# A change to a kernel

A Trainium2 kernel in Tile. Each change is traced through the code before it is run; then its result is given, and at the end why.

## The inputs

From the reference program:

~~~python
kernel_name = 'mk_adj_resnorm_d2_adj_128_413832'
def setup_inputs(seed: int = 0):
    np.random.seed(seed)
    _w = jnp.asarray
    def _rec_inputs():
        import jax
        import jax.numpy as jnp
        _gk = jax.random.key(seed)
        x = -0.0005207 + 1.001 * jax.random.normal(jax.random.fold_in(_gk, 1), (16, 1024, 128), jnp.float32)
        _a = jax.random.bernoulli(jax.random.fold_in(_gk, 2), 0.015625, (16, 1024, 1024))
        _a = jnp.logical_or(_a, jnp.swapaxes(_a, -1, -2))
        _a = jnp.logical_or(_a, jnp.eye(1024, dtype=bool))
        _af = _a.astype(jnp.float32)
        adj = _af
        return x, adj
    x, adj = _rec_inputs()
    def _L0_gnn_setup():
        import jax, jax.numpy as jnp
        import numpy as np
        B, N, D = (16, 1024, 128)
        key = jax.random.key(seed)
        ks = jax.random.split(key, 12)
        x = jax.random.normal(ks[0], (B, N, D), dtype=jnp.float32)
        adj = jax.random.randint(ks[1], (B, N, N), 0, 2).astype(jnp.float32)
        Ww = jax.random.normal(ks[2], (D, D), dtype=jnp.float32) * 0.05
        Wb = jax.random.normal(ks[3], (D,), dtype=jnp.float32) * 0.05
        A = jax.random.normal(ks[4], (D, D), dtype=jnp.float32) * 0.05
        wi_u = jax.random.normal(ks[5], (D,), dtype=jnp.float32) * 0.05
        wi_x = jax.random.normal(ks[6], (D,), dtype=jnp.float32) * 0.05
        wf_u = jax.random.normal(ks[7], (D,), dtype=jnp.float32) * 0.05
        wf_x = jax.random.normal(ks[8], (D,), dtype=jnp.float32) * 0.05
        wo_u = jax.random.normal(ks[9], (D,), dtype=jnp.float32) * 0.05
        wo_x = jax.random.normal(ks[10], (D,), dtype=jnp.float32) * 0.05
        return {'x': x, 'adj': adj, 'Ww': Ww, 'Wb': Wb, 'A': A, 'wi_u': wi_u, 'wi_x': wi_x, 'wf_u': wf_u, 'wf_x': wf_x, 'wo_u': wo_u, 'wo_x': wo_x}
    _L0_gnn_all = _L0_gnn_setup()
    _L0_gnn_in = {k: v for k, v in _L0_gnn_all.items() if k in ('Ww', 'Wb', 'A', 'wi_u', 'wi_x', 'wf_u', 'wf_x', 'wo_u', 'wo_x', )}
    del _L0_gnn_all
    def _L1_gnn_setup():
        import jax, jax.numpy as jnp
        import numpy as np
        B, N, F, D, H = (16, 1024, 128, 128, 4)
        key = jax.random.key(seed)
        k1, k2, k3, k4, k5 = jax.random.split(key, 5)
        s = 1.0 / np.sqrt(F)
        return {'X': jax.random.normal(k1, (B, N, F), dtype=jnp.float32), 'A': jax.random.uniform(k2, (B, N, N), dtype=jnp.float32), 'conv_w': jax.random.normal(k3, (H, F, D), dtype=jnp.float32) * s, 'conv_b': jax.random.normal(k4, (H, D), dtype=jnp.float32) * s, 'attn_w': jax.random.normal(k5, (H, D, D), dtype=jnp.float32) * s}
    _L1_gnn_all = _L1_gnn_setup()
    _L1_gnn_in = {k: v for k, v in _L1_gnn_all.items() if k in ('conv_w', 'conv_b', 'attn_w', )}
    del _L1_gnn_all
    return {
        "x": x,
        "adj": adj,
        "L0_gnn_Ww": _L0_gnn_in["Ww"],
        "L0_gnn_Wb": _L0_gnn_in["Wb"],
        "L0_gnn_A": _L0_gnn_in["A"],
        "L0_gnn_wi_u": _L0_gnn_in["wi_u"],
        "L0_gnn_wi_x": _L0_gnn_in["wi_x"],
        "L0_gnn_wf_u": _L0_gnn_in["wf_u"],
        "L0_gnn_wf_x": _L0_gnn_in["wf_x"],
        "L0_gnn_wo_u": _L0_gnn_in["wo_u"],
        "L0_gnn_wo_x": _L0_gnn_in["wo_x"],
        "L1_gnn_conv_w": _L1_gnn_in["conv_w"],
        "L1_gnn_conv_b": _L1_gnn_in["conv_b"],
        "L1_gnn_attn_w": _L1_gnn_in["attn_w"],
    }
~~~

## The kernel

This version passes the check below.

~~~python
from collections import deque
from contextlib import ExitStack
import concourse.bass as bass
import concourse.tile as tile
from concourse import mybir
from concourse.bass import ts
from concourse.masks import make_identity
from concourse._compat import with_exitstack
F32 = mybir.dt.float32
AF = mybir.ActivationFunctionType
ALU = mybir.AluOpType
AX = mybir.AxisListType
PSUM = bass.MemoryType.PSUM
P = 128
EPS = 1e-5
@with_exitstack
def two_layer_adjacency_kernel(
    ctx: ExitStack,
    tc: tile.TileContext,
    x: bass.AP,
    xT: bass.AP,
    adjT: bass.AP,
    Ww: bass.AP,
    Wb: bass.AP,
    A: bass.AP,
    wi_u: bass.AP,
    wi_x: bass.AP,
    wf_u: bass.AP,
    wf_x: bass.AP,
    wo_u: bass.AP,
    wo_x: bass.AP,
    conv_w: bass.AP,
    conv_b: bass.AP,
    attn_w: bass.AP,
    out: bass.AP,
):
    nc = tc.nc
    B, N, D = x.shape
    H = conv_w.shape[0]
    assert D == P and N % 512 == 0
    NB = N // P
    NH = N // 512
    BH = NB // NH
    consts = ctx.enter_context(tc.tile_pool(name="consts", bufs=1))
    adjp = ctx.enter_context(tc.tile_pool(name="adjp", bufs=2 * NB))
    sb = ctx.enter_context(tc.tile_pool(name="sb", bufs=2))
    ps_sc = ctx.enter_context(tc.tile_pool(name="ps_sc", bufs=4, space=PSUM))
    dram = ctx.enter_context(tc.tile_pool(name="dram", bufs=2, space=bass.MemoryType.DRAM))
    ps_acc = ctx.enter_context(tc.tile_pool(name="ps_acc", bufs=1, space=PSUM))
    ctx.enter_context(tc.manual_schedule())
    def small(name):
        return ps_sc.tile([P, 512], F32, tag="sc", name=name)
    ident = consts.tile([P, P], F32, name="ident")
    make_identity(nc, ident)
    mhalf = consts.tile([P, NB], F32, name="mhalf")
    nc.gpsimd.memset(mhalf, -0.5)
    a_in = consts.tile([P, P], F32, name="a_in")
    nc.sync.dma_start(a_in, A)
    ww_in = consts.tile([P, P], F32, name="ww_in")
    nc.sync.dma_start(ww_in, Ww)
    wb_col = consts.tile([P, 1], F32, name="wb_col")
    nc.sync.dma_start(wb_col, Wb.rearrange("(d o) -> d o", o=1))
    G = D + 4
    KG = 512 // G
    GROUPS = [range(k, min(k + KG, NB)) for k in range(0, NB, KG)]
    wwT_g = consts.tile([P, G], F32, name="wwT_g")
    ident_g = consts.tile([P, D + 3], F32, name="ident_g")
    wwT = wwT_g[:, :D]
    nc.gpsimd.tensor_copy(ident_g[:, :D], ident)
    wb_row = consts.tile([P, G], F32, name="wb_row")
    nc.gpsimd.memset(wb_row[:, D:G], 0.0)
    gate_u, gate_x = ident_g[:, D : D + 3], wwT_g[:, D : D + 3]
    for t, ws in ((gate_x, (wi_x, wf_x, wo_x)), (gate_u, (wi_u, wf_u, wo_u))):
        for g, w in enumerate(ws):
            nc.scalar.dma_start(t[:, g : g + 1], w.rearrange("(d o) -> d o", o=1))
        if t is gate_x:
            nc.scalar.dma_start(wb_row[:, :D], Wb.partition_broadcast(P))
    def load_late_weights():
        nc.sync.dma_start(cw_in[0:1], conv_b.rearrange("(o h) d -> o h d", o=1))
        nc.sync.dma_start(cw_in[1:P], conv_w[:, 0 : D - 1, :].rearrange("h f d -> f h d"))
        nc.sync.dma_start(cw_last, conv_w[:, D - 1 : D, :].rearrange("h f d -> f h d"))
        nc.sync.dma_start(aw, attn_w.rearrange("h i j -> i h j"))
    cw_in = sb.tile([P, H, D], F32, tag="s1", name="cw_in", bufs=4)
    cw_last = consts.tile([1, H, D], F32, name="cw_last")
    but_first = consts.tile([1, P], F32, name="but_first")
    nc.gpsimd.memset(but_first, 1.0)
    nc.gpsimd.memset(but_first[:, 0:1], 0.0)
    aw = sb.tile([P, H, D], F32, tag="s1", name="aw", bufs=4)
    cw = consts.tile([P, H, D], F32, name="cw")
    cwT = sb.tile([P, H, P], F32, tag="s1", name="cwT", bufs=4)
    caT = sb.tile([P, H, P], F32, tag="s1", name="caT", bufs=4)
    ms = consts.tile([P, H, P], F32, name="ms")
    a_sym = consts.tile([P, P], F32, name="a_sym")
    s_ww = consts.tile([P, P], F32, name="s_ww")
    q_w = consts.tile([P, P], F32, name="q_w")
    c_col = consts.tile([P, 1], F32, name="c_col")
    sb_col = consts.tile([P, 1], F32, name="sb_col")
    b_wide = consts.tile([P, P], F32, name="b_wide")
    pw = small("pw")
    nc.tensor.transpose(pw[:, :P], a_in, ident)
    nc.tensor.transpose(pw[:, P : 2 * P], ww_in, ident)
    nc.vector.tensor_add(a_sym, pw[:, :P], a_in)
    nc.vector.tensor_copy(b_wide, wb_col.to_broadcast([P, P]))
    pw2 = small("pw2")
    nc.tensor.matmul(pw2[:, :P], a_sym, ww_in, start=True, stop=True)
    nc.tensor.matmul(pw2[:, P : P + 1], a_sym, wb_col, start=True, stop=True)
    nc.vector.tensor_copy(s_ww, pw2[:, :P])
    nc.vector.tensor_copy(sb_col, pw2[:, P : P + 1])
    nc.scalar.copy(wwT, pw[:, P : 2 * P])
    pw3 = small("pw3")
    nc.tensor.matmul(pw3[:, :P], s_ww, ww_in, start=True, stop=True)
    nc.tensor.matmul(pw3[:, P : P + 1], s_ww, wb_col, start=True, stop=True)
    nc.tensor.matmul(pw3[:, P + 1 : P + 2], b_wide, sb_col, start=True, stop=True)
    nc.vector.tensor_copy(q_w, pw3[:, :P])
    nc.vector.tensor_copy(c_col, pw3[:, P : P + 1])
    nc.vector.tensor_copy(wwT_g[:, G - 1 : G], pw3[:, P : P + 1])
    nc.vector.tensor_copy(wb_row[:, G - 1 : G], pw3[:, P + 1 : P + 2])
    def join_weights():
        pt = small("p_last")
        nc.tensor.matmul(pt, but_first, cw_last.rearrange("o h d -> o (h d)"), start=True, stop=True)
        nc.vector.tensor_sub(
            cw.rearrange("p h d -> p (h d)"), cw_in.rearrange("p h d -> p (h d)"), pt
        )
        yield
        pt = small("p_cwT")
        for hd in range(H):
            nc.tensor.transpose(pt[:, ts(hd, P)], cw[:, hd, :], ident)
        nc.scalar.copy(cwT.rearrange("p h f -> p (h f)"), pt)
        yield
        pt = small("p_caT")
        for hd in range(H):
            nc.tensor.matmul(pt[:, ts(hd, P)], aw[:, hd, :], cwT[:, hd, :], start=True, stop=True)
        nc.scalar.copy(caT.rearrange("p h f -> p (h f)"), pt)
        yield
        pt = small("p_m")
        for hd in range(H):
            nc.tensor.matmul(pt[:, ts(hd, P)], caT[:, hd, :], cwT[:, hd, :], start=True, stop=True)
        nc.scalar.copy(ms.rearrange("p h f -> p (h f)"), pt)
    pending = deque()
    DELAY = 2
    def push(back):
        pending.append(back)
        if len(pending) > DELAY:
            pending.popleft()()
    def layernorm(t, dst, name):
        st = sb.tile([P, NB, nc.vector.BN_STATS_DIM], F32, tag="st", name=f"st_{name}")
        mv = sb.tile([P, NB, 2], F32, tag="mv", name=f"mv_{name}")
        for k in range(NB):
            nc.vector.bn_stats(st[:, k, :], t[:, k, :])
        for k in range(NB):
            nc.vector.bn_aggr(mv[:, k, :], st[:, k, :])
        rs = sb.tile([P, NB], F32, tag="rs", name=f"rs_{name}")
        nc.vector.tensor_scalar_add(rs, mv[:, :, 1], EPS)
        nc.gpsimd.tensor_tensor(rs, rs, mhalf, ALU.pow)
        yield
        for k in range(NB):
            nc.vector.tensor_scalar(
                dst[:, k, :], t[:, k, :], mv[:, k, 0:1], rs[:, k : k + 1],
                ALU.subtract, ALU.mult,
            )
    def project_T(dst, w, src, bias, name):
        for q in range(NH):
            ps = small(f"pT_{name}_{q}")
            nc.tensor.matmul(ps, w, src[:, ts(q, 512)], start=True, stop=True)
            if bias is None:
                nc.scalar.copy(dst[:, ts(q, 512)], ps)
            else:
                nc.scalar.activation(dst[:, ts(q, 512)], ps, AF.Identity, bias=bias)
    def project_rows(dst, w, src, bias_row, name):
        for q in range(NH):
            ps = small(f"pR_{name}_{q}")
            psv = ps.rearrange("p (k d) -> p k d", d=D)
            for k in range(BH):
                nc.tensor.matmul(psv[:, k, :], src[:, ts(q * BH + k, P)], w, start=True, stop=True)
            nc.vector.tensor_add(
                dst[:, q * BH : (q + 1) * BH, :], psv,
                bias_row.unsqueeze(1).to_broadcast([P, BH, D]),
            )
    Q = 32
    def turn(dst, src, name):
        t = sb.tile([P, N], F32, tag="turn", name=f"turn_{name}", bufs=1)
        nc.vector.transpose(t.rearrange("p (k d) -> p k d", d=P), src)
        d = dram.tile([P, N], F32, tag="turn", name=f"dram_{name}")
        nc.sync.dma_start(d, t)
        dv = d.rearrange("(a i) (k c j) -> c i k a j", i=Q, c=P // Q, j=Q)
        for c in range(P // Q):
            nc.sync.dma_start(
                dst[ts(c, Q)].rearrange("i (k a j) -> i k a j", a=P // Q, j=Q), dv[c]
            )
    adj_t, x_t, x1_t = {}, {}, {}
    def layer0(b):
        xTb = sb.tile([P, N], F32, tag="xT", name=f"xT_{b}")
        nc.sync.dma_start(xTb, xT[b])
        adj_t[b] = []
        for j in range(NB):
            t = adjp.tile([P, N], F32, tag="adj", name=f"adj_{b}_{j}")
            nc.sync.dma_start(t, adjT[b, ts(j, P), :])
            adj_t[b].append(t)
        xb = sb.tile([P, NB, D], F32, tag="x", name=f"x_{b}", bufs=1)
        nc.sync.dma_start(xb, x[b].rearrange("(k p) d -> p k d", p=P))
        if b == 0:
            load_late_weights()
        qT = sb.tile([P, N], F32, tag="qT0", name=f"qT0_{b}", bufs=1)
        h = sb.tile([P, NB, G], F32, tag="h0", name=f"h0_{b}", bufs=1)
        project_T(qT, q_w, xTb, c_col, f"q0_{b}")
        yield
        for ks in GROUPS:
            ps = small(f"pR_h0_{b}_{ks[0]}")[:, : len(ks) * G].rearrange("p (k d) -> p k d", d=G)
            for i, k in enumerate(ks):
                nc.tensor.matmul(ps[:, i, :], xTb[:, ts(k, P)], wwT_g, start=True, stop=True)
            nc.vector.tensor_add(
                h[:, ks[0] : ks[-1] + 1, :], ps,
                wb_row.unsqueeze(1).to_broadcast([P, len(ks), G]),
            )
        yield
        acc = ps_acc.tile([P, N], F32, tag="acc0", name=f"acc0_{b}")
        held, raw, scored = {}, {}, {}
        def score(j):
            raw[j] = sb.tile([P, N - j * P], F32, tag=f"raw{j}", name=f"raw_{b}_{j}", bufs=1)
            scored[j] = []
            for q in range(NH):
                ps = ps_sc.tile([P, 512], F32, tag="sc", name=f"sc0_{b}_{j}_{q}")
                turned = min(max(j - q * BH, 0), BH)
                for i in range(turned):
                    k = q * BH + i
                    nc.tensor.transpose(ps[:, ts(i, P)], raw[k][:, ts(j - k, P)], ident)
                lo, at = q * 512 + turned * P, (q + 1) * 512
                scored[j].append((q * 512, lo, ps[:, : turned * P]))
                if lo < at:
                    new = raw[j][:, lo - j * P : at - j * P]
                    nc.tensor.matmul(
                        ps[:, turned * P :], qT[:, ts(j, P)], xTb[:, lo:at], start=True, stop=True
                    )
                    nc.scalar.activation(
                        new, ps[:, turned * P :], AF.Identity, bias=h[:, j, G - 1 : G]
                    )
                    scored[j].append((lo, at, new))
        def front(j):
            s = sb.tile([P, N], F32, tag="s0", name=f"s0_{b}_{j}", bufs=3)
            for at0, at1, e in scored.pop(j):
                if at0 < at1:
                    nc.vector.scalar_tensor_tensor(
                        s[:, at0:at1], adj_t[b][j][:, at0:at1], 0.0, e,
                        op0=ALU.is_gt, op1=ALU.mult,
                    )
            nmax = sb.tile([P, 1], F32, tag="nmax", name=f"nmax_{b}_{j}", bufs=4)
            nc.vector.tensor_reduce(nmax, s, AX.X, ALU.max, negate=True)
            z = sb.tile([P, 1], F32, tag="z", name=f"z_{b}_{j}", bufs=4)
            nc.scalar.activation(s, s, AF.Exp, bias=nmax, accum_out=z)
            if b:
                nc.gpsimd.tensor_mul(s, s, adj_t[b][j])
            held[j] = s, z
        def middle(j):
            s, z = held[j]
            if not b:
                nc.vector.tensor_mul(s, s, adj_t[b][j])
            rz = sb.tile([P, 1], F32, tag="rz", name=f"rz_{b}_{j}", bufs=4)
            nc.vector.reciprocal(rz, z)
            hz = sb.tile([P, D], F32, tag="hz", name=f"hz_{b}_{j}", bufs=4)
            nc.scalar.mul(hz, h[:, j, :D], rz)
            held[j] = s, hz
        def back(j):
            s, hz = held.pop(j)
            for q in range(NH):
                nc.tensor.matmul(
                    acc[:, ts(q, 512)], hz, s[:, ts(q, 512)],
                    start=(j == 0), stop=(j == NB - 1),
                )
        ahead = 0 if b else 1
        for j in range(ahead + 1):
            score(j)
        front(0)
        yield
        for j in range(NB):
            if j + 1 < NB:
                if j + 1 + ahead < NB:
                    score(j + 1 + ahead)
                front(j + 1)
                yield
            middle(j)
            if j:
                back(j - 1)
            yield
        back(NB - 1)
        hpT = sb.tile([P, N], F32, tag="qT0", name=f"hpT_{b}", bufs=1)
        for q in range(NH):
            nc.scalar.activation(hpT[:, ts(q, 512)], acc[:, ts(q, 512)], AF.Relu)
        yield
        hp = sb.tile([P, NB, D + 3], F32, tag="hp", name=f"hp_{b}", bufs=1)
        for ks in GROUPS:
            pt = small(f"pt0_{b}_{ks[0]}")[:, : len(ks) * (D + 3)]
            pt = pt.rearrange("p (k d) -> p k d", d=D + 3)
            for i, k in enumerate(ks):
                nc.tensor.matmul(pt[:, i, :], hpT[:, ts(k, P)], ident_g, start=True, stop=True)
            nc.scalar.copy(hp[:, ks[0] : ks[-1] + 1, :], pt)
            if ks is GROUPS[-2]:
                yield
        gate = sb.tile([P, NB, 3], F32, tag="gate", name=f"gate_{b}")
        gflat = gate.rearrange("p k g -> p (k g)")
        nc.vector.tensor_add(gate, hp[:, :, D : D + 3], h[:, :, D : D + 3])
        nc.scalar.activation(gflat, gflat, AF.Exp, scale=-1.0)
        nc.vector.tensor_scalar_add(gflat, gflat, 1.0)
        nc.vector.reciprocal(gflat, gflat)
        u = sb.tile([P, NB, D], F32, tag="u", name=f"u0_{b}", bufs=1)
        nc.gpsimd.tensor_mul(u, xb, gate[:, :, 1:2].to_broadcast([P, NB, D]))
        yield
        for q in range(NH):
            for i in range(BH):
                k = q * BH + i
                nc.vector.scalar_tensor_tensor(
                    u[:, k, :], hp[:, k, :D], gate[:, k, 0:1], u[:, k, :],
                    op0=ALU.mult, op1=ALU.add,
                )
            nc.scalar.activation(
                u[:, q * BH : (q + 1) * BH, :], u[:, q * BH : (q + 1) * BH, :], AF.Tanh
            )
        yield
        for k in range(NB):
            nc.vector.scalar_tensor_tensor(
                u[:, k, :], u[:, k, :], gate[:, k, 2:3], xb[:, k, :], op0=ALU.mult, op1=ALU.add
            )
        x1 = sb.tile([P, NB, D + 1], F32, tag="x1", name=f"x1_{b}")
        nc.gpsimd.memset(x1[:, :, 0:1], 1.0)
        yield from layernorm(u, x1[:, :, 1 : D + 1], f"0_{b}")
        x1_t[b] = x1
    x1T_t, h1_t, u_t = {}, {}, {}
    def turn_x1(b):
        if b:
            x1T_t[b] = sb.tile([P, N], F32, tag="x1T", name=f"x1T_{b}")
            turn(x1T_t[b], x1_t[b][:, :, 0:D], f"x1_{b}")
            return
        x1T = sb.tile([P, N], F32, tag="x1T", name=f"x1T_{b}")
        for q in range(NH):
            pt = small(f"pt1_{b}_{q}")
            for i in range(BH):
                nc.tensor.transpose(pt[:, ts(i, P)], x1_t[b][:, q * BH + i, 0:D], ident)
            nc.scalar.copy(x1T[:, ts(q, 512)], pt)
        x1T_t[b] = x1T
    def rows(b, ks):
        for k in ks:
            h1_t[b, k] = sb.tile([P, H * D], F32, tag="h1", name=f"h1_{b}_{k}", bufs=NB + 2)
            ps = small(f"pR1_{b}_{k}")
            nc.tensor.matmul(
                ps, x1T_t[b][:, ts(k, P)], cw.rearrange("p h d -> p (h d)"), start=True, stop=True
            )
            nc.scalar.copy(h1_t[b, k], ps)
    def head_uT(b, hd):
        uT = sb.tile([P, N], F32, tag="uT1", name=f"uT1_{b}_{hd}")
        project_T(uT, ms[:, hd, :], x1T_t[b], None, f"u1_{b}_{hd}")
        u_t[b, hd] = uT
    acc1_t, sum_t = {}, {}
    def layer1_step(b, hd, m):
        x1T, h1, uT = x1T_t[b], h1_t[b, m], u_t[b, hd]
        adj = adj_t[b][m]
        if m == 0:
            acc1_t[b, hd] = ps_acc.tile([P, N], F32, tag="acc1", name=f"acc1_{b}_{hd}")
        acc = acc1_t[b, hd]
        s = sb.tile([P, N], F32, tag="s1", name=f"s1_{b}_{hd}_{m}", bufs=4)
        for q in range(NH):
            ps = ps_sc.tile([P, 512], F32, tag="sc", name=f"sc1_{b}_{hd}_{m}_{q}")
            nc.tensor.matmul(ps, x1T[:, ts(m, P)], uT[:, ts(q, 512)], start=True, stop=True)
            nc.vector.tensor_mul(s[:, ts(q, 512)], ps, adj[:, ts(q, 512)])
        nc.scalar.activation(s, s, AF.Tanh)
        def back():
            for q in range(NH):
                nc.tensor.matmul(
                    acc[:, ts(q, 512)], h1[:, ts(hd, D)], s[:, ts(q, 512)],
                    start=(m == 0), stop=(m == NB - 1),
                )
            if m == NB - 1:
                if hd == 0:
                    sum_t[b] = sb.tile([P, N], F32, tag="sum", name=f"sum_{b}", bufs=1)
                for q in range(NH):
                    o, a = sum_t[b][:, ts(q, 512)], acc[:, ts(q, 512)]
                    if hd == 0:
                        nc.vector.tensor_scalar_max(o, a, 0.0)
                    else:
                        nc.vector.scalar_tensor_tensor(o, a, 0.0, o, op0=ALU.max, op1=ALU.add)
        push(back)
    def layer1_end(b):
        x1 = x1_t[b][:, :, 1 : D + 1]
        y = sb.tile([P, NB, D], F32, tag="u", name=f"y_{b}", bufs=1)
        if b + 1 < B:
            turn(y.rearrange("p k d -> p (k d)"), sum_t[b].rearrange("p (k d) -> p k d", d=P), f"sum_{b}")
            yield
            nc.vector.scalar_tensor_tensor(y, y, 1.0 / H, x1, op0=ALU.mult, op1=ALU.add)
        for q in range(NH if b + 1 == B else 0):
            pt = small(f"pt2_{b}_{q}")
            for i in range(BH):
                nc.tensor.transpose(pt[:, ts(i, P)], sum_t[b][:, ts(q * BH + i, P)], ident)
            rows = slice(q * BH, (q + 1) * BH)
            nc.vector.scalar_tensor_tensor(
                y[:, rows, :], pt.rearrange("p (k d) -> p k d", d=D), 1.0 / H, x1[:, rows, :],
                op0=ALU.mult, op1=ALU.add,
            )
        nc.vector.scalar_tensor_tensor(y, y, 0.0, x1, op0=ALU.max, op1=ALU.add)
        yield
        yield from layernorm(y, y, f"1_{b}")
        nc.gpsimd.dma_start(out[b].rearrange("(k p) d -> p k d", p=P), y)
    first, join = layer0(0), None
    for step, _ in enumerate(first):
        if step == 2 * NB:
            join = join_weights()
        if step >= 2 * NB:
            next(join, None)
    for _ in join:
        pass
    turn_x1(0)
    head_uT(0, 0)
    rows(0, range(NB))
    BETWEEN = range(24)
    ENDING = (DELAY, DELAY + 3, DELAY + 4, DELAY + 5)
    end = None
    for b in range(B):
        nxt = layer0(b + 1) if b + 1 < B else None
        for hd in range(H):
            for m in range(NB):
                layer1_step(b, hd, m)
                if end is not None and hd == 0 and m in ENDING:
                    next(end, None)
                if nxt is not None and hd * NB + m in BETWEEN:
                    next(nxt, None)
                last = hd == H - 1
                if last and b + 1 == B:
                    continue
                if last:
                    if m == 0:
                        assert b + 1 in x1_t
                        turn_x1(b + 1)
                    elif m == NB - 3:
                        head_uT(b + 1, 0)
                    elif m == NB - 2:
                        rows(b + 1, range(NB // 2))
                    elif m == NB - 1:
                        rows(b + 1, range(NB // 2, NB))
                elif m == NB - 4:
                    head_uT(b, hd + 1)
        end = layer1_end(b)
    while pending:
        pending.popleft()()
    for _ in end:
        pass
_OUT = ((16, 1024, 128), "float32")
_WEIGHTS = [
    "L0_gnn_Ww", "L0_gnn_Wb", "L0_gnn_A", "L0_gnn_wi_u", "L0_gnn_wi_x", "L0_gnn_wf_u",
    "L0_gnn_wf_x", "L0_gnn_wo_u", "L0_gnn_wo_x", "L1_gnn_conv_w", "L1_gnn_conv_b",
    "L1_gnn_attn_w",
]
def kernel(**inputs):
    import numpy as np
    import concourse.bacc as bacc
    from concourse.bass_utils import run_bass_kernel_spmd
    x = np.asarray(inputs["x"])
    adj = np.asarray(inputs["adj"])
    host = {"x": x, "xT": x.swapaxes(1, 2), "adjT": adj.swapaxes(1, 2)}
    host.update({name: np.asarray(inputs[name]) for name in _WEIGHTS})
    nc = bacc.Bacc("TRN2", target_bir_lowering=False, num_devices=1)
    arrays, args = {}, []
    for name, a in host.items():
        a = np.ascontiguousarray(a)
        arrays[f"in_{name}_dram"] = a
        args.append(
            nc.dram_tensor(
                f"in_{name}_dram", a.shape, mybir.dt.from_np(a.dtype), kind="ExternalInput"
            ).ap()
        )
    shape, dtype = _OUT
    args.append(
        nc.dram_tensor("out_dram", shape, mybir.dt.from_np(np.dtype(dtype)), kind="ExternalOutput").ap()
    )
    with tile.TileContext(nc) as tc:
        two_layer_adjacency_kernel(tc, *args)
    r = run_bass_kernel_spmd(nc, [arrays], core_ids=[0])
    return r.results[0]["out_dram"]
~~~

## The check

Each version is built for the chip and then run in the instruction-level simulator with its race detector on. The run must end, and the outputs must be finite and agree with the reference within bounds. A version can fail by a data race, a semaphore race, a deadlock, NaN or inf, wrong values, a read of memory that it has not written, or a refusal by the build. The simulator fills memory that was never written with NaN and refuses most reads of bytes that still belong to an earlier tile. Tile gives a tile its slot at its first write; tiles of one tag take their slots in the order in which the code first writes them, while other ready work may be reordered; a deadlock over slots is found when the kernel is built.

## Change 1, to the kernel above

~~~diff
--- before.py
+++ after.py
@@ -1,5 +1,6 @@
 from collections import deque
 from contextlib import ExitStack
+from functools import partial
 import concourse.bass as bass
 import concourse.tile as tile
 from concourse import mybir
@@ -81,7 +82,7 @@
         nc.sync.dma_start(cw_last, conv_w[:, D - 1 : D, :].rearrange("h f d -> f h d"))
         nc.sync.dma_start(aw, attn_w.rearrange("h i j -> i h j"))
     cw_in = sb.tile([P, H, D], F32, tag="s1", name="cw_in", bufs=4)
-    cw_last = consts.tile([1, H, D], F32, name="cw_last")
+    cw_last = sb.tile([1, H, D], F32, tag="turn", name="cw_last", bufs=2)
     but_first = consts.tile([1, P], F32, name="but_first")
     nc.gpsimd.memset(but_first, 1.0)
     nc.gpsimd.memset(but_first[:, 0:1], 0.0)
@@ -178,7 +179,7 @@
             )
     Q = 32
     def turn(dst, src, name):
-        t = sb.tile([P, N], F32, tag="turn", name=f"turn_{name}", bufs=1)
+        t = sb.tile([P, N], F32, tag="turn", name=f"turn_{name}", bufs=2)
         nc.vector.transpose(t.rearrange("p (k d) -> p k d", d=P), src)
         d = dram.tile([P, N], F32, tag="turn", name=f"dram_{name}")
         nc.sync.dma_start(d, t)
@@ -189,140 +190,160 @@
             )
     adj_t, x_t, x1_t = {}, {}, {}
     def layer0(b):
-        xTb = sb.tile([P, N], F32, tag="xT", name=f"xT_{b}")
-        nc.sync.dma_start(xTb, xT[b])
-        adj_t[b] = []
-        for j in range(NB):
-            t = adjp.tile([P, N], F32, tag="adj", name=f"adj_{b}_{j}")
-            nc.sync.dma_start(t, adjT[b, ts(j, P), :])
-            adj_t[b].append(t)
-        xb = sb.tile([P, NB, D], F32, tag="x", name=f"x_{b}", bufs=1)
-        nc.sync.dma_start(xb, x[b].rearrange("(k p) d -> p k d", p=P))
-        if b == 0:
-            load_late_weights()
-        qT = sb.tile([P, N], F32, tag="qT0", name=f"qT0_{b}", bufs=1)
-        h = sb.tile([P, NB, G], F32, tag="h0", name=f"h0_{b}", bufs=1)
-        project_T(qT, q_w, xTb, c_col, f"q0_{b}")
-        yield
-        for ks in GROUPS:
-            ps = small(f"pR_h0_{b}_{ks[0]}")[:, : len(ks) * G].rearrange("p (k d) -> p k d", d=G)
-            for i, k in enumerate(ks):
-                nc.tensor.matmul(ps[:, i, :], xTb[:, ts(k, P)], wwT_g, start=True, stop=True)
-            nc.vector.tensor_add(
-                h[:, ks[0] : ks[-1] + 1, :], ps,
-                wb_row.unsqueeze(1).to_broadcast([P, len(ks), G]),
+        t = {}
+        def load():
+            t["xT"] = sb.tile([P, N], F32, tag="xT", name=f"xT_{b}")
+            nc.sync.dma_start(t["xT"], xT[b])
+            adj_t[b] = []
+            for j in range(NB):
+                a = adjp.tile([P, N], F32, tag="adj", name=f"adj_{b}_{j}")
+                nc.sync.dma_start(a, adjT[b, ts(j, P), :])
+                adj_t[b].append(a)
+        def load_x():
+            t["x"] = sb.tile([P, NB, D], F32, tag="x", name=f"x_{b}", bufs=1)
+            nc.sync.dma_start(t["x"], x[b].rearrange("(k p) d -> p k d", p=P))
+        def project_q():
+            t["qT"] = sb.tile([P, N], F32, tag="qT0", name=f"qT0_{b}", bufs=1)
+            project_T(t["qT"], q_w, t["xT"], c_col, f"q0_{b}")
+        def project_h():
+            h = t["h"] = sb.tile([P, NB, G], F32, tag="h0", name=f"h0_{b}", bufs=1)
+            for ks in GROUPS:
+                ps = small(f"pR_h0_{b}_{ks[0]}")[:, : len(ks) * G]
+                ps = ps.rearrange("p (k d) -> p k d", d=G)
+                for i, k in enumerate(ks):
+                    nc.tensor.matmul(ps[:, i, :], t["xT"][:, ts(k, P)], wwT_g, start=True, stop=True)
+                nc.vector.tensor_add(
+                    h[:, ks[0] : ks[-1] + 1, :], ps,
+                    wb_row.unsqueeze(1).to_broadcast([P, len(ks), G]),
+                )
+            t["gate"] = sb.tile([P, NB, 3], F32, tag="gate", name=f"gate_{b}")
+            nc.vector.tensor_copy(t["gate"], h[:, :, D : D + 3])
+        def score(j):
+            if j == 0:
+                t["R"] = sb.tile([P, NB, NB, P], F32, tag="R", name=f"R_{b}", bufs=1)
+            for q in range(j // BH, NH):
+                ps = ps_sc.tile([P, 512], F32, tag="sc", name=f"sc0_{b}_{j}_{q}")
+                lo, at = max(q * 512, j * P), (q + 1) * 512
+                nc.tensor.matmul(
+                    ps[:, : at - lo], t["qT"][:, ts(j, P)], t["xT"][:, lo:at], start=True, stop=True
+                )
+                nc.scalar.activation(
+                    t["R"][:, lo // P : at // P, j, :],
+                    ps[:, : at - lo].rearrange("p (k d) -> p k d", d=P),
+                    AF.Identity, bias=t["h"][:, j, G - 1 : G],
+                )
+        def turn_score(j):
+            R, L, w = t["R"], NB - 1 - j, (NB - 1 - j) * P
+            if b == 0:
+                for l0 in range(0, L, 4):
+                    ls = range(j + 1 + l0, min(j + 5 + l0, NB))
+                    ps = small(f"turn0_{j}_{l0}")
+                    for i, l in enumerate(ls):
+                        nc.tensor.transpose(ps[:, ts(i, P)], R[:, l, j, :], ident)
+                    nc.scalar.copy(
+                        R[:, j, ls[0] : ls[-1] + 1, :],
+                        ps[:, : len(ls) * P].rearrange("p (l d) -> p l d", d=P),
+                    )
+                return
+            sq = sb.tile([P, N], F32, tag="turn", name=f"turn0_{b}_{j}", bufs=2)
+            nc.vector.transpose(
+                sq[:, :w].rearrange("p (l d) -> p l d", d=P), R[:, j + 1 :, j, :]
             )
-        yield
-        acc = ps_acc.tile([P, N], F32, tag="acc0", name=f"acc0_{b}")
-        held, raw, scored = {}, {}, {}
-        def score(j):
-            raw[j] = sb.tile([P, N - j * P], F32, tag=f"raw{j}", name=f"raw_{b}_{j}", bufs=1)
-            scored[j] = []
-            for q in range(NH):
-                ps = ps_sc.tile([P, 512], F32, tag="sc", name=f"sc0_{b}_{j}_{q}")
-                turned = min(max(j - q * BH, 0), BH)
-                for i in range(turned):
-                    k = q * BH + i
-                    nc.tensor.transpose(ps[:, ts(i, P)], raw[k][:, ts(j - k, P)], ident)
-                lo, at = q * 512 + turned * P, (q + 1) * 512
-                scored[j].append((q * 512, lo, ps[:, : turned * P]))
-                if lo < at:
-                    new = raw[j][:, lo - j * P : at - j * P]
-                    nc.tensor.matmul(
-                        ps[:, turned * P :], qT[:, ts(j, P)], xTb[:, lo:at], start=True, stop=True
-                    )
-                    nc.scalar.activation(
-                        new, ps[:, turned * P :], AF.Identity, bias=h[:, j, G - 1 : G]
-                    )
-                    scored[j].append((lo, at, new))
-        def front(j):
-            s = sb.tile([P, N], F32, tag="s0", name=f"s0_{b}_{j}", bufs=3)
-            for at0, at1, e in scored.pop(j):
-                if at0 < at1:
-                    nc.vector.scalar_tensor_tensor(
-                        s[:, at0:at1], adj_t[b][j][:, at0:at1], 0.0, e,
-                        op0=ALU.is_gt, op1=ALU.mult,
-                    )
+            d = dram.tile([P, w], F32, tag=f"turn0_{j}", name=f"dram0_{b}_{j}")
+            nc.sync.dma_start(d, sq[:, :w])
+            dv = d.rearrange("(a i) (l c j) -> c i l a j", i=Q, c=P // Q, j=Q)
+            for c in range(P // Q):
+                nc.sync.dma_start(
+                    R[ts(c, Q), j, j + 1 :, :].rearrange("i l (a j) -> i l a j", j=Q),
+                    dv[c],
+                )
+        def mask(j):
+            s = t["R"][:, :, j, :]
+            adj = adj_t[b][j].rearrange("p (k d) -> p k d", d=P)
+            nc.vector.scalar_tensor_tensor(s, adj, 0.0, s, op0=ALU.is_gt, op1=ALU.mult)
             nmax = sb.tile([P, 1], F32, tag="nmax", name=f"nmax_{b}_{j}", bufs=4)
-            nc.vector.tensor_reduce(nmax, s, AX.X, ALU.max, negate=True)
-            z = sb.tile([P, 1], F32, tag="z", name=f"z_{b}_{j}", bufs=4)
-            nc.scalar.activation(s, s, AF.Exp, bias=nmax, accum_out=z)
-            if b:
-                nc.gpsimd.tensor_mul(s, s, adj_t[b][j])
-            held[j] = s, z
-        def middle(j):
-            s, z = held[j]
-            if not b:
-                nc.vector.tensor_mul(s, s, adj_t[b][j])
+            nc.vector.tensor_reduce(nmax, s, AX.XY, ALU.max, negate=True)
+            t["z", j] = sb.tile([P, 1], F32, tag="z", name=f"z_{b}_{j}", bufs=4)
+            nc.scalar.activation(s, s, AF.Exp, bias=nmax, accum_out=t["z", j])
+        def weigh(j):
+            s = t["R"][:, :, j, :]
+            nc.vector.tensor_mul(s, s, adj_t[b][j].rearrange("p (k d) -> p k d", d=P))
             rz = sb.tile([P, 1], F32, tag="rz", name=f"rz_{b}_{j}", bufs=4)
-            nc.vector.reciprocal(rz, z)
-            hz = sb.tile([P, D], F32, tag="hz", name=f"hz_{b}_{j}", bufs=4)
-            nc.scalar.mul(hz, h[:, j, :D], rz)
-            held[j] = s, hz
+            nc.vector.reciprocal(rz, t["z", j])
+            t["hz", j] = sb.tile([P, D], F32, tag="hz", name=f"hz_{b}_{j}", bufs=4)
+            nc.scalar.mul(t["hz", j], t["h"][:, j, :D], rz)
+            if j:
+                back(j - 1)
         def back(j):
-            s, hz = held.pop(j)
+            if j == 0:
+                t["acc"] = ps_acc.tile([P, N], F32, tag="acc0", name=f"acc0_{b}")
             for q in range(NH):
                 nc.tensor.matmul(
-                    acc[:, ts(q, 512)], hz, s[:, ts(q, 512)],
+                    t["acc"][:, ts(q, 512)], t["hz", j], t["R"][:, ts(q, BH), j, :],
                     start=(j == 0), stop=(j == NB - 1),
                 )
-        ahead = 0 if b else 1
-        for j in range(ahead + 1):
-            score(j)
-        front(0)
-        yield
+        def relu():
+            back(NB - 1)
+            t["hpT"] = sb.tile([P, N], F32, tag="turn", name=f"hpT_{b}", bufs=2)
+            for q in range(NH):
+                nc.scalar.activation(t["hpT"][:, ts(q, 512)], t["acc"][:, ts(q, 512)], AF.Relu)
+        def rows_hp(groups):
+            if groups[0] is GROUPS[0]:
+                t["hp"] = sb.tile([P, NB, D + 3], F32, tag="hp", name=f"hp_{b}", bufs=1)
+            for ks in groups:
+                pt = small(f"pt0_{b}_{ks[0]}")[:, : len(ks) * (D + 3)]
+                pt = pt.rearrange("p (k d) -> p k d", d=D + 3)
+                for i, k in enumerate(ks):
+                    nc.tensor.matmul(pt[:, i, :], t["hpT"][:, ts(k, P)], ident_g, start=True, stop=True)
+                nc.scalar.copy(t["hp"][:, ks[0] : ks[-1] + 1, :], pt)
+        def gates():
+            gate = t["gate"]
+            gflat = gate.rearrange("p k g -> p (k g)")
+            nc.vector.tensor_add(gate, t["hp"][:, :, D : D + 3], gate)
+            nc.scalar.activation(gflat, gflat, AF.Exp, scale=-1.0)
+            nc.vector.tensor_scalar_add(gflat, gflat, 1.0)
+            nc.vector.reciprocal(gflat, gflat)
+            t["u"] = sb.tile([P, NB, D], F32, tag="u", name=f"u0_{b}", bufs=1)
+            nc.gpsimd.tensor_mul(t["u"], t["x"], gate[:, :, 1:2].to_broadcast([P, NB, D]))
+        def inner():
+            u, gate, hp = t["u"], t["gate"], t["hp"]
+            for q in range(NH):
+                for k in range(q * BH, (q + 1) * BH):
+                    nc.vector.scalar_tensor_tensor(
+                        u[:, k, :], hp[:, k, :D], gate[:, k, 0:1], u[:, k, :],
+                        op0=ALU.mult, op1=ALU.add,
+                    )
+                nc.scalar.activation(
+                    u[:, q * BH : (q + 1) * BH, :], u[:, q * BH : (q + 1) * BH, :], AF.Tanh
+                )
+        def outer():
+            u, gate = t["u"], t["gate"]
+            for k in range(NB):
+                nc.vector.scalar_tensor_tensor(
+                    u[:, k, :], u[:, k, :], gate[:, k, 2:3], t["x"][:, k, :],
+                    op0=ALU.mult, op1=ALU.add,
+                )
+            t["x1"] = sb.tile([P, NB, D + 1], F32, tag="x1", name=f"x1_{b}")
+            nc.gpsimd.memset(t["x1"][:, :, 0:1], 1.0)
+            t["norm"] = layernorm(u, t["x1"][:, :, 1 : D + 1], f"0_{b}")
+        def finish():
+            next(t["norm"], None)
+            x1_t[b] = t["x1"]
+        pieces = {
+            "L": load, "Q": project_q, "H": project_h, "X": load_x, "R": relu,
+            "P": lambda: rows_hp(GROUPS[:-1]), "p": lambda: rows_hp(GROUPS[-1:]),
+            "G": gates, "I": inner, "O": outer, "V": lambda: next(t["norm"]), "N": finish,
+        }
         for j in range(NB):
+            for name, piece in (("S", score), ("A", mask), ("B", weigh)):
+                pieces[f"{name}{j}"] = partial(piece, j)
             if j + 1 < NB:
-                if j + 1 + ahead < NB:
-                    score(j + 1 + ahead)
-                front(j + 1)
-                yield
-            middle(j)
-            if j:
-                back(j - 1)
-            yield
-        back(NB - 1)
-        hpT = sb.tile([P, N], F32, tag="qT0", name=f"hpT_{b}", bufs=1)
-        for q in range(NH):
-            nc.scalar.activation(hpT[:, ts(q, 512)], acc[:, ts(q, 512)], AF.Relu)
-        yield
-        hp = sb.tile([P, NB, D + 3], F32, tag="hp", name=f"hp_{b}", bufs=1)
-        for ks in GROUPS:
-            pt = small(f"pt0_{b}_{ks[0]}")[:, : len(ks) * (D + 3)]
-            pt = pt.rearrange("p (k d) -> p k d", d=D + 3)
-            for i, k in enumerate(ks):
-                nc.tensor.matmul(pt[:, i, :], hpT[:, ts(k, P)], ident_g, start=True, stop=True)
-            nc.scalar.copy(hp[:, ks[0] : ks[-1] + 1, :], pt)
-            if ks is GROUPS[-2]:
-                yield
-        gate = sb.tile([P, NB, 3], F32, tag="gate", name=f"gate_{b}")
-        gflat = gate.rearrange("p k g -> p (k g)")
-        nc.vector.tensor_add(gate, hp[:, :, D : D + 3], h[:, :, D : D + 3])
-        nc.scalar.activation(gflat, gflat, AF.Exp, scale=-1.0)
-        nc.vector.tensor_scalar_add(gflat, gflat, 1.0)
-        nc.vector.reciprocal(gflat, gflat)
-        u = sb.tile([P, NB, D], F32, tag="u", name=f"u0_{b}", bufs=1)
-        nc.gpsimd.tensor_mul(u, xb, gate[:, :, 1:2].to_broadcast([P, NB, D]))
-        yield
-        for q in range(NH):
-            for i in range(BH):
-                k = q * BH + i
-                nc.vector.scalar_tensor_tensor(
-                    u[:, k, :], hp[:, k, :D], gate[:, k, 0:1], u[:, k, :],
-                    op0=ALU.mult, op1=ALU.add,
-                )
-            nc.scalar.activation(
-                u[:, q * BH : (q + 1) * BH, :], u[:, q * BH : (q + 1) * BH, :], AF.Tanh
-            )
-        yield
-        for k in range(NB):
-            nc.vector.scalar_tensor_tensor(
-                u[:, k, :], u[:, k, :], gate[:, k, 2:3], xb[:, k, :], op0=ALU.mult, op1=ALU.add
-            )
-        x1 = sb.tile([P, NB, D + 1], F32, tag="x1", name=f"x1_{b}")
-        nc.gpsimd.memset(x1[:, :, 0:1], 1.0)
-        yield from layernorm(u, x1[:, :, 1 : D + 1], f"0_{b}")
-        x1_t[b] = x1
+                pieces[f"T{j}"] = partial(turn_score, j)
+        return pieces
+    def run(pieces, names):
+        for name in names.split():
+            if name in pieces:
+                pieces.pop(name)()
     x1T_t, h1_t, u_t = {}, {}, {}
     def turn_x1(b):
         if b:
@@ -338,7 +359,7 @@
         x1T_t[b] = x1T
     def rows(b, ks):
         for k in ks:
-            h1_t[b, k] = sb.tile([P, H * D], F32, tag="h1", name=f"h1_{b}_{k}", bufs=NB + 2)
+            h1_t[b, k] = sb.tile([P, H * D], F32, tag="h1", name=f"h1_{b}_{k}", bufs=NB + 1)
             ps = small(f"pR1_{b}_{k}")
             nc.tensor.matmul(
                 ps, x1T_t[b][:, ts(k, P)], cw.rearrange("p h d -> p (h d)"), start=True, stop=True
@@ -397,44 +418,60 @@
         yield
         yield from layernorm(y, y, f"1_{b}")
         nc.gpsimd.dma_start(out[b].rearrange("(k p) d -> p k d", p=P), y)
-    first, join = layer0(0), None
-    for step, _ in enumerate(first):
-        if step == 2 * NB:
-            join = join_weights()
-        if step >= 2 * NB:
-            next(join, None)
-    for _ in join:
-        pass
+    first, second, join = layer0(0), layer0(1), join_weights()
+    run(first, "L X")
+    load_late_weights()
+    run(second, "L")
+    run(first, "Q H S0 T0 S1 A0 T1 S2 T2 S3 A1 B0 T3 S4 T4 S5 A2 B1 T5 S6 T6 S7")
+    run(first, "A3 B2 A4 B3")
+    run(second, "Q")
+    run(first, "A5 B4 A6 B5 A7 B6")
+    next(join)
+    run(first, "B7 R")
+    next(join)
+    run(second, "H S0")
+    run(first, "P p")
+    run(second, "T0 S1")
+    next(join)
+    run(first, "G")
+    run(second, "T1 S2")
+    next(join, None)
+    run(first, "I")
+    run(second, "T2 S3 T3 S4")
+    run(first, "O V")
+    run(second, "S5 T4 S6 T5 S7 T6")
+    run(first, "N")
     turn_x1(0)
     head_uT(0, 0)
     rows(0, range(NB))
-    BETWEEN = range(24)
-    ENDING = (DELAY, DELAY + 3, DELAY + 4, DELAY + 5)
-    end = None
+    BETWEEN = [
+        "L Q", "H", "S0", "T0 S1", "T1 S2", "T2 A0", "B0 S3", "T3 A1",
+        "B1 S4", "T4 A2", "B2 S5", "T5 A3", "B3 S6", "T6 A4", "B4 S7", "A5",
+        "B5", "A6", "B6", "A7", "B7", "X R", "P", "p G",
+        "I", "O", "V", "N", "", "", "", "",
+    ]
+    ENDING = (DELAY, DELAY + 2, DELAY + 4, DELAY + 6)
+    end, nxt = None, second
     for b in range(B):
-        nxt = layer0(b + 1) if b + 1 < B else None
-        for hd in range(H):
-            for m in range(NB):
-                layer1_step(b, hd, m)
-                if end is not None and hd == 0 and m in ENDING:
-                    next(end, None)
-                if nxt is not None and hd * NB + m in BETWEEN:
-                    next(nxt, None)
-                last = hd == H - 1
-                if last and b + 1 == B:
-                    continue
-                if last:
-                    if m == 0:
-                        assert b + 1 in x1_t
-                        turn_x1(b + 1)
-                    elif m == NB - 3:
-                        head_uT(b + 1, 0)
-                    elif m == NB - 2:
-                        rows(b + 1, range(NB // 2))
-                    elif m == NB - 1:
-                        rows(b + 1, range(NB // 2, NB))
-                elif m == NB - 4:
-                    head_uT(b, hd + 1)
+        if b:
+            nxt = layer0(b + 1) if b + 1 < B else {}
+        for step in range(H * NB):
+            hd, m = divmod(step, NB)
+            layer1_step(b, hd, m)
+            if b and step == 0:
+                rows(b, range(NB // 2, NB))
+            if end is not None and step in ENDING:
+                next(end, None)
+            run(nxt, BETWEEN[step])
+            if hd == H - 1 and b + 1 < B:
+                if m == NB - 4:
+                    turn_x1(b + 1)
+                elif m == NB - 1:
+                    head_uT(b + 1, 0)
+                    rows(b + 1, range(NB // 2))
+            elif hd < H - 1 and m == NB - 4:
+                head_uT(b, hd + 1)
+        assert not nxt
         end = layer1_end(b)
     while pending:
         pending.popleft()()
~~~

### Trace

1. The diff, hunk by hunk.
- Import of `partial`.
- `cw_last` leaves `consts` for `sb` tag `turn`, bufs=2.
- `turn`'s tile goes from bufs=1 to bufs=2.
- `layer0` becomes a dict of pieces. Tags `raw0`..`raw7` and `s0` go, and `R` [P,8,8,128] comes. `hpT` moves from `qT0` to `turn`, `gate` is written early, and DRAM tags `turn0_j` are new.
- `h1` goes from 10 to 9 slots.
- The driver uses explicit strings: `second` starts in the preamble, `rows(b, 4..7)` moves to step 0 of the next batch, `turn_x1` to step 28, and `ENDING` is (2,4,6,8).

2. Does SBUF still fit? Per partition, in bytes.
- `consts`: eight 512 tiles 4096, `cw`+`ms` 4096, `wwT_g`+`ident_g`+`wb_row` 1580, small columns 44; sum 9816.
- `adjp`: 16*4096 = 65536.
- `sb`: xT 8192, x 4096, qT0 4096, h0 4224, R 32768, turn 8192, nmax/z/rz 48, hz 2048, hp 4192, gate 192, u 4096, x1 8256, st/mv/rs 576 (six stats per bn record assumed), x1T 8192, h1 18432, uT1 8192, s1 16384, sum 4096; sum 136272.
- Total 211624. Rounding each tile to 32 bytes adds about 472, giving 212096.

The Trainium skill's SBUF page leaves about 208 KiB = 212992 after the descriptor scratch. About 900 bytes remain. The old total by the same count is 209576, so growth is 2048. It fits under this rounding; a coarser padding rule would be the risk.

3. `cw_last` in `turn`: is the slot taken before it is read? Its first write is in `load_late_weights()`, after `run(first, "L X")`. Its only read is the `p_last` matmul at the first `next(join)`, after B6. The first batch turns by TensorE (`if b == 0`), so no `sq` exists yet. The next `turn` tile is `hpT_0` in "B7 R", which takes the second slot. `sq` of `turn0_1_0` takes `cw_last`'s slot after that read. `turn0_1_1` needs `hpT_0`'s slot, whose reads "P p" precede "T0 S1". No cycle arises. The partition-0-only tile is read on partition 0 only.

4. Later use of `turn`: steps 3 to 13 hold `sq` tiles, step 21 `hpT`, read at 22 and 23, step 28 `turn_x1`, and step 2 of the next batch `layer1_end`. Each finishes its reads in code order before a third tile is asked for, so two slots suffice.

5. The index meaning of R. `score(j)` computes rows of block j and columns lo..at and writes `R[:, lo//P : at//P, j, :]`.
- j=0: q=0 gives k 0..3, q=1 gives 4..7.
- j=5: range(1,2), lo=640, at=1024, 384 columns, k 5..7.
- j=7: lo=896, 128 columns, k=7.

`turn_score(j)` fills `R[:, j, l, :]` for l>j from `R[:, l, j, :]`. That slot means row block l, column block j, the transpose of row j, column l. The form is symmetric because `a_sym` is A plus its transpose and the bias terms are added before turning. The values are right.

6. Batch 0 turn: j=0 has L=7, l0=0 gives ls 1..4 (512 columns), l0=4 gives 5..7 (384). j=6 gives ls 7. j=7 is not in the dict. The copy's destination [P,len,128] matches the rearranged PSUM view.

7. Other batches: the 32x32 transpose leaves sq[32a+i, l, 32c+j'] = in[32a+j', l, 32c+i], the block behaviour in the Trainium skill's VectorE page. `dv[c]` has order i,l,a,j' and lands at R[32c+i, j, l, 32a+j'], which is the full transpose. Partitions move only in dim 0 of the SBUF side, through `ts(c, Q)`. For j=6, w=128 and all extents are at least 1. Only `sq[:, :w]` is written and only that is read. DRAM tag `turn0_j` has shape [P,w] fixed per j.

8. Does in-place masking destroy a block before it is turned? `mask(j)` overwrites `R[:, :, j, :]`, so T_j and all T_k with k<j must come first. In `first`: T0 before A0; T1 before A1; T2 before "S5 A2"; T3, T4, T5, T6 precede A3. In BETWEEN: T0 at 3, T2 A0 at 5, T3 A1 at 7, T4 A2 at 9, T5 A3 at 11, T6 A4 at 13; S7 at 14 precedes A7 at 19. For `second`, all S and T run in the preamble. Every byte of row j is therefore written before A_j reads it, and T_j reads raw data. The SBUF hazards are Tile's to order.

9. R has one slot. R_0's last reader is `back(7)` inside piece "R"; second's S0 follows in code. R_1's last read is step 21 of b=0, and R_2 starts at step 2 of b=1. `qT0`: second's "Q" comes after first's S7. `h0`: second's "H" follows B7, the last `hz` read; the gate columns were copied out by `tensor_copy(t["gate"], ...)`. `gate` has two slots. `x`: second's X is at step 21, after first's O. These all close.

10. h1 with nine slots. At step 31 of batch b, pending holds backs m=6 and m=7, so two old tiles live; `rows(b+1, 0..3)` makes six. At step 0 of b+1, `layer1_step` pushes and pops back 6, leaving old 7 plus four; `rows(b, 4..7)` makes 9 exactly. Block 4 is first used at step 4. There is no slot cycle, though there is no spare either.

11. `adj`: batch 2 loads at b=1 step 0 into batch 0's slots, whose muls were all emitted. `x1`: x1_2 is at step 25 of b=1, after `layer1_end(0)` finished at step 8. `u`: y_0 spans steps 2..8 and u0 starts at 23. `sum`: back (3,7) pops at step 1, the turn reads at step 2, and the next sum is written at step 9. The four `ENDING` entries match three yields plus the finish.

12. Operands. The moving operand `R[:, ts(q, BH), j, :]` is [P,4,128] against an output [P,512]; both carry 512 elements and one bank, and the operand's later dims are element steps. Whether the builder compares ranks is not printed. `AX.XY` reduces both free axes, and `accum_out` sums along the free elements into z. The masked multiply moves to VectorE with both inputs at partition 0, so the Trainium skill's quadrant hazard is absent. GpSimd receives no PSUM operand.

13. PSUM: 4 `sc` banks, 2 for acc0, 2 for acc1, eight in all. No score is held in a bank any longer. `acc0` is first written in B1, after the earlier `relu`. In each bank `start=(j == 0)` opens one group.

14. Driver: `run` skips popped names, so b=0's "L Q" does nothing. N at 27 precedes `turn_x1` at 28. `assert not nxt` holds, since all L, Q, H, S, T, A, B, X, R, P, p, G, I, O, V, N occur in the list, and the last batch has `{}`. Join's four calls cover its three yields and end, before `rows(0, ...)` reads `cw`.

15. Weighing: no fault was reached. The riskiest new access is `mask(j)` reading the lower blocks in R, closed by "T0 S1 A0 T1" and its BETWEEN counterpart. What is left is the 900-byte margin and the rank of the matmul operand. The forecast is a pass.

Verdict before the run: it passes the check (chance of passing: 85 in 100).

### Result

The version passed the check.

## Why change 1 passed

A near version deadlocked:

~~~text
DeadlockException: Deadlock detected!
Tile x1_1_1074 (needed by I-1075, InstMemset from kernel.py::322) is waiting for a slot of tag 'x1' of pool 'sb' (bufs=1); all of that tag's slots are held by x1_0_529.
Tile sc1_0_3_6_0_1155 (needed by I-1156, InstMatmult from kernel.py::377) is waiting for a slot of tag 'sc' of pool 'ps_sc' (bufs=4); all of that tag's slots are held by sc1_0_3_4_0_1126, sc1_0_3_4_1_1129, sc1_0_3_5_0_1145, sc1_0_3_5_1_1148.
If the tiles on a line above must be live at the same time, raise bufs= for their tag or give some of them another tag.
  line 503, in kernel: with tile.TileContext(nc) as tc:
~~~

From that version to this one (the hunks that bear on the fault; 4 others are left out):

~~~diff
--- before.py
+++ after.py
@@ -319,5 +324,5 @@
                     op0=ALU.mult, op1=ALU.add,
                 )
-            t["x1"] = sb.tile([P, NB, D + 1], F32, tag="x1", name=f"x1_{b}", bufs=1)
+            t["x1"] = sb.tile([P, NB, D + 1], F32, tag="x1", name=f"x1_{b}")
             nc.gpsimd.memset(t["x1"][:, :, 0:1], 1.0)
             t["norm"] = layernorm(u, t["x1"][:, :, 1 : D + 1], f"0_{b}")
~~~

The place that could most easily break is the lifetime of `x1`. Batch 0's tile stays live until `layer1_end(0)`, which runs at steps 2 to 8 of batch 1, last reads `x1_t[b]`, at step 4. Piece "O" writes `x1_1` at step 25 of batch 0. Two tiles must therefore coexist. The line `t["x1"] = sb.tile([P, NB, D + 1], F32, tag="x1", name=f"x1_{b}")` takes the two slots of pool `sb`. The next request, `x1_2` at step 25 of batch 1, comes after `x1_0`'s last read.

The near version had `bufs=1` on that line, and its message names this: `x1_1_1074`, needed by the memset, waits for the slot held by `x1_0_529`. Its second line is likely a consequence. Piece "N" at step 27 has VectorE write the normalised `x1_1`, so later `nc.vector.tensor_mul` work queues behind it, and the score banks of head 3, m=4 and m=5, are never released for m=6. `x1_0`'s release needs `layer1_end(0)`, which lies after that work.

The deciding rule, from the code and the message: a tag needs as many slots as it has tiles live at once. The build found the cycle, so no program reached a chip. The passing kernel before the change also left `x1` at two slots.

The trace in hindsight. The forecast was right. Step 11 decided it: it placed `x1_2` at step 25 of batch 1, after `layer1_end(0)` ended at step 8, which is sound only with two slots. It did not spell out that `x1_0` and `x1_1` overlap, and step 15 named `mask` as the riskiest access instead. The space sum recounts to 211624 bytes, 212096 after 32-byte rounding, leaving under 900 of about 208 KiB. Step 2 assumed six statistics per record and that rounding; step 12 left the builder's rank check open. The pass settles that the build accepts the space and the [P,4,128] moving operand. The nine `h1` slots in step 10 also recount exactly.

To carry over. When a pipelined rewrite produces a batch's tile before the previous batch's last read, count the tiles of that tag live together, and check that the tag's `bufs`, including the pool default, covers them.
